# A change to a kernel

A Trainium2 kernel in raw Bass. Each change is traced through the code before it is run; then its result is given, and at the end why.

## The inputs

From the reference program:

~~~python
kernel_name = 'mk_seq_postln_d1_jaxref_r4_56b29e'
~~~

The reference program's inputs, by name, type and shape:

~~~text
L0_attn_x: float32 [8, 1024, 256]
L0_attn_mask: int32 [2, 512]
L0_attn_Wq: float32 [256, 256]
L0_attn_Wk: float32 [256, 256]
L0_attn_Wv: float32 [256, 256]
L0_attn_gq: float32 [16]
L0_attn_bq: float32 [16]
L0_attn_gk: float32 [16]
L0_attn_bk: float32 [16]
L0_attn_Wo: float32 [256, 256]
L0_attn_bo: float32 [256]
L0_ffn_wqkv: float32 [2, 256, 1536]
L0_ffn_q_scale: float32 [2, 64]
L0_ffn_k_scale: float32 [2, 64]
L0_ffn_wo: float32 [2, 512, 256]
L0_ffn_ln_g: float32 [2, 256]
L0_ffn_ln_b: float32 [2, 256]
L0_ffn_w1: float32 [2, 256, 1364]
L0_ffn_b1: float32 [2, 1364]
L0_ffn_w2: float32 [2, 682, 256]
L0_ffn_b2: float32 [2, 256]
~~~

## The kernel

This version passes the check below. Parts that the changes do not touch are left out, as marked.

~~~python
from contextlib import ExitStack
import concourse.bass as bass
from concourse import mybir
F32 = mybir.dt.float32
F32R = mybir.dt.float32r
BF16 = mybir.dt.bfloat16
ALU = mybir.AluOpType
ACT = mybir.ActivationFunctionType
AX = mybir.AxisListType
# ... lines 10 to 16 stand in the diff
    eng.sem_inc(spare, 1)
def causal_attention(nc, x, w_qkv, w_out, ln_g, ln_b, b_out, ident_in, mask_in, x_mid):
    B, L, E = x.shape[0] - 1, x.shape[1], x.shape[2]
    TILES = L // P
    KC = E // P
    D = 16
    GROUPS = 4
    HG = 4
    QW = HG * D
    GW = 3 * QW
    M = TILES * HG
    CH = BANK // P
    CHUNKS = TILES // CH
    PARTS = 3
    SR = PARTS * D
    STACK = 64
    VW = 32
    NP = 4
    LAG = 2
    PAIRS = TILES // 2
    pieces = [(j, i, k0, min(k0 + BANK, (i + 1) * P), i if k0 == 0 else TILES - CH + i)
              for j in range(HG) for i in range(TILES) for k0 in range(0, (i + 1) * P, BANK)]
    units = [(j, c, kt, max(0, kt - c * CH) * P) for c in range(CHUNKS) for j in range(HG) for kt in range((c + 1) * CH)]
    first_of = [0, HG * CH]
    NS = 3
    R = len(units)
    assert len(pieces) == R
    with ExitStack() as ctx:
        def sb(name, shape, dt=F32):
            return ctx.enter_context(nc.sbuf_tensor(name, shape, dt))
        def ps(name, shape, dt=F32):
            return ctx.enter_context(nc.psum_tensor(name, shape, dt))
        def sem(name):
            return ctx.enter_context(nc.semaphore("a_" + name))
        ident = sb("a_ident", [P, P])
        ident_b = sb("a_ident_b", [P, P], BF16)
        mask_f = sb("a_mask_f", [P, 2, P])
        mask_b = sb("a_mask_b", [P, 2, P], BF16)
        g_row = sb("a_g_row", [P, 2, HG, D])
        b_row = sb("a_b_row", [P, 2, HG, D])
        bo_row = sb("a_bo_row", [P, E])
        w_hi = sb("a_w_hi", [P, KC, GROUPS, GW], F32R)
        w_lo = sb("a_w_lo", [P, KC, GROUPS, GW], F32R)
        wo_hi = sb("a_wo_hi", [P, KC, E], F32R)
        wo_lo = sb("a_wo_lo", [P, KC, E], F32R)
        half = sb("a_half", [P, 2 * M])
        xb = sb("a_xb", [P, TILES, E])
        xr = sb("a_xr", [P, TILES, E])
        xT_hi = sb("a_xT_hi", [P, KC, L], F32R)
        xT_lo = sb("a_xT_lo", [P, KC, L], F32R)
        qk = sb("a_qk", [P, 2, M, D])
        qkc = sb("a_qkc", [P, 2, M, D])
        qk_sq = sb("a_qk_sq", [P, 2, M, D])
        st = sb("a_st", [P, 3, 2 * M])
        part = [sb(f"a_part_q{i}", [P, M, STACK], F32R) for i in range(2)]
        part_k = sb("a_part_k", [P, M, STACK], F32R)
        qT = sb("a_qT", [P, 2, L], F32R)
        qmT = sb("a_qmT", [P, 2, L], F32R)
        kT = [sb(f"a_kT{i}", [P, 2, L], F32R) for i in range(2)]
        vals = sb("a_vals", [P, GROUPS, TILES, HG, VW])
        pm = sb("a_pm", [P, HG, 2 * TILES - CH])
        pT = sb("a_pT", [P, NP, BANK])
        ot = sb("a_ot", [P, CHUNKS, BANK])
        inv = sb("a_inv", [P, CHUNKS, M // CHUNKS])
        on = sb("a_on", [P, TILES, E])
        oT_hi = sb("a_oT_hi", [P, KC, P], F32R)
        oT_lo = sb("a_oT_lo", [P, KC, P], F32R)
# ... lines 84 to 89 left out
        S = [ps(f"a_S{i}", [P, BANK]) for i in range(NS)]
# ... lines 91 to 97 left out
        d_x, d_r, d_y = sem("d_x"), sem("d_r"), sem("d_y")
# ... lines 99 to 115 left out
        veps_ok, yr_ok, y_ok = sem("veps_ok"), sem("yr_ok"), sem("y_ok")
        spare = sem("spare")
# ... lines 118 to 124 left out
        def _(sp):
# ... lines 126 to 135 left out
            for s in range(3):
                end = LEAD + B * (L + 1)
                sp.dma_start(x_mid[s, LEAD:end, :].rearrange("(b r) e -> b r e", b=B)[:, 0, :],
                             zrow[0:B, :]).then_inc(d_z[s], 16)
                sp.dma_start(x_mid[s, end:end + TAIL - 1, :].rearrange("(t p) e -> p t e", p=P),
                             zrow[:, :].unsqueeze(1).broadcast_to([P, (TAIL - 1) // P, E])).then_inc(d_z[s], 16)
                sp.dma_start(x_mid[s, end + TAIL - 1:end + TAIL, :], zrow[0:1, :]).then_inc(d_z[s], 16)
            sp.wait_ge(w_ready, 2 * KC + 2)
            sp.dma_start(xb[:, :, :], x[0].rearrange("(t p) e -> p t e", p=P)).then_inc(d_x, 16)
            with sp.Fori(0, B) as b:
                sp.wait_ge(xT_done, (b + 1) * PAIRS)
                sp.dma_start(xb[:, :, :], x[b + 1].rearrange("(t p) e -> p t e", p=P)).then_inc(d_x, 16)
                sp.wait_ge(y_ok, (b + 1) * TILES)
                sp.dma_start(x_mid[0, bass.ds(LEAD - L + b * (L + 1), L), :].rearrange("(t p) e -> p t e", p=P),
                             xr[:, :, :]).then_inc(d_y, 16)
                sp.wait_ge(d_y, (b + 1) * 16)
                sp.dma_start(xr[:, :, :], x[b].rearrange("(t p) e -> p t e", p=P)).then_inc(d_r, 16)
            sp.wait_ge(y_ok, (B + 1) * TILES)
            sp.dma_start(x_mid[0, LEAD + B * (L + 1) - L:LEAD + B * (L + 1), :].rearrange("(t p) e -> p t e", p=P),
                         xr[:, :, :]).then_inc(d_y, 16)
            sp.wait_ge(d_y, (B + 1) * 16)
# ... lines 157 to 159 left out
        def _(pool):
# ... lines 161 to 172 left out
            def front(f):
# ... lines 174 to 182 left out
                pool.tensor_tensor(st[:, 2, :], st[:, 1, :], half[:, :], ALU.pow).then_inc(rstd_ok, 1)
                pool.wait_ge(scaled_ok, 2 * f + 2)
                for s in range(2):
                    t = pool.tensor_tensor(
                        qkc[:, s].rearrange("p (t h) d -> p t (h d)", h=HG),
                        qk[:, s].rearrange("p (t h) d -> p t (h d)", h=HG),
                        b_row[:, s].rearrange("p h d -> p (h d)").unsqueeze(1).broadcast_to([P, TILES, QW]), ALU.add)
                t.then_inc(norm_ok, 1)
            def finish_bias(b):
                pool.wait_ge(d_r, (b + 1) * 16)
                pool.tensor_tensor(xr[:, :, :], xr[:, :, :], bo_row[:, :].unsqueeze(1).broadcast_to([P, TILES, E]),
                                   ALU.add).then_inc(bias_ok, 1)
# ... lines 195 to 445 left out
        def _(dve):
# ... lines 447 to 469 left out
            def norm_sum(f, s):
                dve.wait_ge(qkv_ok, (f + 1) * PAIRS)
                dve.tensor_reduce(st[:, 0, s * M:(s + 1) * M], qk[:, s], AX.X, ALU.add).then_inc(sum_ok, 1)
            def norm_centre(f, s):
                dve.wait_ge(sum_ok, 2 * f + s + 1)
                dve.scalar_tensor_tensor(qkc[:, s], st[:, 0, s * M:(s + 1) * M].unsqueeze(2).broadcast_to([P, M, D]),
                                         -1.0 / D, qk[:, s], ALU.mult, ALU.add).then_inc(cen_ok, 1)
            def norm_squares(f, s):
                dve.wait_ge(sq_ok, f + 1)
                dve.tensor_reduce(st[:, 0, s * M:(s + 1) * M], qk_sq[:, s], AX.X, ALU.add).then_inc(sumsq_ok, 1)
            def norm_variance(f, s):
                dve.wait_ge(sumsq_ok, 2 * f + 2)
                dve.tensor_scalar(st[:, 1, :], st[:, 0, :], 1.0 / D, EPS, ALU.mult, ALU.add).then_inc(var_ok, 1)
            def norm_scale(f, s):
                dve.wait_ge(rstd_ok, f + 1)
                dve.wait_ge(gain_ok, f + 1)
                dve.tensor_tensor(qk[:, s], qk[:, s], st[:, 2, s * M:(s + 1) * M].unsqueeze(2).broadcast_to([P, M, D]),
# ... lines 487 to 529 left out
            def residual(b, i):
# ... lines 531 to 533 left out
                dve.tensor_tensor(xr[:, i, :], X[1][:, 0:E], xr[:, i, :], ALU.add).then_inc(res_ok, 1)
            def statistics(b, i):
                dve.wait_ge(res_ok, b * TILES + i + 1)
                dve.bn_stats(bn[:, i, :], xr[:, i, :]).then_inc(bn_ok, 1)
            def variance(b):
                wait_alone(dve, bn_ok, (b + 1) * TILES, spare)
# ... lines 540 to 543 left out
                dve.tensor_scalar(rstd[:, 0, :], mv[:, :, 1], EPS, None, ALU.add).then_inc(veps_ok, 1)
            def scale(b):
                dve.wait_ge(yr_ok, b + 1)
                for i in range(TILES):
                    dve.tensor_scalar(xr[:, i, :], xr[:, i, :], mv[:, i, 0:1], rstd[:, 1, i:i + 1],
                                      ALU.subtract, ALU.mult).then_inc(y_ok, 1)
# ... lines 550 to 598 left out
def local_layers(nc, xs, B, out, rot, rot_scale, w_qkv, w_out, ident_in, mask_in, ln_gb, w1, b1, w2, b2):
    LAYERS = 2
    L, E = out.shape[1], out.shape[2]
# ... lines 602 to 605 left out
    TILES = L // P
# ... lines 607 to 615 left out
    GT = 4
    NG = L // P // GT
    assert NG == 2
    NGL = B * NG
    with ExitStack() as ctx:
# ... lines 621 to 651 left out
        S = ps("l_S", [P, HH, 2 * P])
# ... lines 653 to 658 left out
        spare = sem("l_spare")
# ... lines 660 to 662 left out
        def sb(name, shape, dt):
            return place.enter_context(nc.sbuf_tensor(name, shape, dt))
# ... lines 665 to 684 left out
        d_y = [sem(f"l_d_y{i}") for i in range(2)]
# ... lines 686 to 693 left out
        rn_ok = [sem(f"l_{n}_rn_ok") for n in "qk"]
        vhi_ok = sem("l_vhi_ok")
        vlo_ok = sem("l_vlo_ok")
        q_terms = sem("l_q_terms")
        q_first = sem("l_q_first")
        qr_ok = sem("l_qr_ok")
        k_terms = sem("l_k_terms")
        k_rot = sem("l_k_rot")
        k_first = sem("l_k_first")
        kr_ok = sem("l_kr_ok")
        qkT_done = sem("l_qkT_done")
        st_hi_ok = sem("l_st_hi_ok")
        st_lo_ok = sem("l_st_lo_ok")
        s_done = sem("l_s_done")
        m_ok = sem("l_m_ok")
        mx_ok = sem("l_mx_ok")
        exp_ok = sem("l_exp_ok")
        ri_ok = sem("l_ri_ok")
        pT_done = sem("l_pT_done")
        pT_hi_ok = sem("l_pT_hi_ok")
        pT_lo_ok = sem("l_pT_lo_ok")
        pv_done = sem("l_pv_done")
        osb_ok = sem("l_osb_ok")
        oT_done = sem("l_oT_done")
        oT_hi_ok = sem("l_oT_hi_ok")
        oT_lo_ok = sem("l_oT_lo_ok")
        wo_done = sem("l_wo_done")
        y_ok = sem("l_y_ok")
        gch = sem("l_gch")
        FZ = (F[0], F[1], F[2], F[1])
        FP = (F[1], F[2], F[0])
        place.close()
        mx2 = sb("m_x", [P, 2, GT, E], F32)
        mh2 = sb("m_h2", [P, 2, GT, P], F32)
        mz = sb("m_z", [P, GT, E], F32)
        mbn = sb("m_bn", [P, GT, 2, 6], F32)
        mmv = sb("m_mv", [P, GT, 2], F32)
        mrs = sb("m_rs", [P, 2, GT], F32)
        zT = sb("m_zT", [P, KC, GT * P], F32)
        zT_hi = sb("m_zT_hi", [P, KC, GT * P], F32R)
        zT_lo = sb("m_zT_lo", [P, KC, GT * P], F32R)
        gel = sb("m_gel", [P, 2, BANK], F32)
        hid = sb("m_hid", [P, 2, BANK], F32)
        hid_hi = sb("m_hid_hi", [P, FT, BANK], F32R)
        hid_lo = sb("m_hid_lo", [P, FT, BANK], F32R)
        my = sb("m_y", [P, GT, E], F32)
        A = [F[0], T[:, 0, :]]
        G = [F[1], T[:, 1, :]]
        ZT = [F[0], F[1]]
        s_flat = S[:, :, :].rearrange("p h n -> p (h n)")
        Y = [F[2], O, s_flat[:, 0:BANK], s_flat[:, BANK:2 * BANK]]
        place.close()
        d_mx, d_my = [sem(f"m_d_x{i}") for i in range(2)], sem("m_d_y")
        bn_ok = sem("m_bn_ok")
        ve_ok = sem("m_ve_ok")
        rs_ok = sem("m_rs_ok")
        z_ok = sem("m_z_ok")
        zT_done = sem("m_zT_done")
        zT_ok = sem("m_zT_ok")
        zhi_ok = sem("m_zhi_ok")
        zlo_ok = sem("m_zlo_ok")
        ag_done = sem("m_ag_done")
        gel_ok = sem("m_gel_ok")
        hid_ok = sem("m_hid_ok")
        hhi_ok = sem("m_hhi_ok")
        hlo_ok = sem("m_hlo_ok")
# ... lines 760 to 766 stand in the diff
        place.close()
        d_f = [sem(f"f_d_x{i}") for i in range(2)]
        d_fo = [sem(f"f_d_o{i}") for i in range(2)]
        f_add, f_bn, f_ag, f_rs, f_ok = (sem(f"f_{n}") for n in ("add", "bn", "ag", "rs", "ok"))
        ENGINES = 5
        def meet(eng, k):
            eng.drain().then_inc(phase, 1)
            wait_alone(eng, phase, ENGINES * k, spare)
        def next_tile(q, u):
            return bass.ds(q * U + u + 1, 1) if u < U - 1 else bass.ds(U - q * U, 1)
        block = ctx.enter_context(nc.Block())
        @block.sync
        def _(sp):
            for n, (dst, src) in enumerate([(ident[:, :], ident_in), (mask_f[:, :, :, :], mask_in),
                                            (rot_sb[:, :, :, :], rot)]):
                sp.dma_start(dst, src).then_inc(d_c[n], 16)
            with sp.Fori(0, LAYERS) as l:
                SPLITS = 2 * (2 * KC + KC + 2)
                parts = ([w_qkv[l, :, k, a * 3 * W // 2:(a + 1) * 3 * W // 2] for k in range(KC) for a in range(2)]
                         + [w1[l, :, k, :] for k in range(KC)] + [w_out[l], w2[l]])
                small = [(rsc[:, :, :], rot_scale[l]), (gb_col[:, :, :], ln_gb[l]), (b1_col[:, :, :], b1[l]),
                         (b2_row[:, :], b2[l])]
                for n, (dst, src) in enumerate(small):
                    sp.dma_start(dst, src).then_inc(d_c[3 + n], 16)
                for n, src in enumerate(parts):
                    if n >= 2:
                        sp.wait_ge(split, l * SPLITS + 2 * (n - 1))
                    src = src if len(src.shape) == 2 else src.rearrange("p a b -> p (a b)")
                    sp.dma_start(stage[:, n % 2, 0:src.shape[1]], src).then_inc(d_c[7 + n % 2], 16)
                def load(r, v):
                    sp.dma_start(xt[:, v, :], xs[l, bass.ds(r + 1, P), :]).then_inc(d_x[v], 16)
                    sp.dma_start(h2[:, v, :], xs[l, bass.ds(r, P), P:E]).then_inc(d_h[v], 16)
                def store(r, c, v):
                    sp.wait_ge(y_ok, c + 2)
                    sp.dma_start(xs[2, bass.ds(r + 1, P), :], yb[:, v, :]).then_inc(d_y[v], 16)
                load(LEAD, 0)
                with sp.Fori(0, B) as b:
                    with sp.Fori(0, TURNS) as q:
                        m = (l * B + b) * TURNS + q
                        row = LEAD + b * (L + 1) + q * (U * P)
                        for u in range(U):
                            load(row + ((u + 1) * P if u < U - 1 else U * P + q), (u + 1) % U)
                            store(row + (u - 1) * P if u else row + q - (P + 1), U * m + l + u, u % 2)
                store(LEAD + B * (L + 1) - 1 - P, (l + 1) * TL + l, 0)
                wait_alone(sp, d_y[0], (l + 1) * (TL // 2 + 1) * 16 + 1, spare)
                wait_alone(sp, d_y[1], (l + 1) * (TL // 2) * 16 + 1, spare)
                meet(sp, 2 * l + 1)
                def mload(r, v):
                    sp.dma_start(mx2[:, v], xs[2, bass.ds(r + 1, GT * P), :].rearrange(
                        "(t p) e -> p t e", p=P)).then_inc(d_mx[v], 16)
                    sp.dma_start(mh2[:, v], xs[2, bass.ds(r, GT * P), P:E].rearrange(
                        "(t p) e -> p t e", p=P)).then_inc(d_mx[v], 16)
                mload(LEAD, 0)
                with sp.Fori(0, B) as b:
                    for g in range(NG):
                        m = (l * B + b) * NG + g
                        r = LEAD + b * (L + 1) + g * (GT * P)
                        mload(r + GT * P + (1 if g == NG - 1 else 0), (g + 1) % 2)
                        sp.wait_ge(my_ok, GT * (m + 1) + 1)
                        sp.dma_start(xs[1, bass.ds(r + 1, GT * P), :].rearrange("(t p) e -> p t e", p=P),
                                     my[:, :, :]).then_inc(d_my, 16)
                        wait_alone(sp, d_my, 16 * (m + 1), spare)
                meet(sp, 2 * l + 2)
# ... lines 830 to 842 stand in the diff
        def _(pool):
            pool.memset(half[:, :], -0.5).then_inc(gch, 1)
            for t in (k_hi, k_lo):
                pool.memset(t[:, :, 1, :].bitcast(F32), 0.0).then_inc(const_ok, 1)
            for t in (v_hi, v_lo):
                pool.memset(t[:, 1, :, :].bitcast(F32), 0.0).then_inc(const_ok, 1)
            pool.memset(xt[:, :, :], 0.0).then_inc(const_ok, 1)
            pool.memset(osb[:, :, :], 0.0).then_inc(const_ok, 1)
            pool.wait_ge(gch, 1)
            with pool.Fori(0, LAYERS) as l:
                def front(f, tile, v):
                    wait_alone(pool, kc_ok, f + 1, spare)
                    k3 = kc[:, :].rearrange("p (h d) -> p h d", h=H)
                    def row(z, a, c):
                        return tab[:, tile, z, a:c].broadcast_to([P, H, c - a])
                    pool.tensor_tensor(ta[:, 1], k3, row(2, 0, D), ALU.mult)
                    pool.tensor_tensor(tb[:, 1, :, 0:D // 2], k3[:, :, D // 2:D], row(3, 0, D // 2), ALU.mult)
                    pool.tensor_tensor(tb[:, 1, :, D // 2:D], k3[:, :, 0:D // 2], row(3, D // 2, D),
                                       ALU.mult).then_inc(k_terms, 1)
                    pool.wait_ge(k_terms, f + 1)
                    pool.tensor_tensor(ta[:, 1], ta[:, 1], tb[:, 1], ALU.add).then_inc(k_rot, 1)
                    pool.wait_ge(ss_ok[1], f + 1)
                    pool.tensor_tensor(rn[:, v, H:2 * H], ss[:, 1, H:2 * H], half[:, 0:H], ALU.pow).then_inc(rn_ok[1], 1)
                    pool.wait_ge(rn_ok[1], f + 1)
                    pool.wait_ge(k_rot, f + 1)
                    pool.tensor_tensor(qd[:, 1, :, 0, :], ta[:, 1],
                                       rn[:, v, H:2 * H].unsqueeze(2).broadcast_to([P, H, D]),
                                       ALU.mult).then_inc(k_first, 1)
                    pool.wait_ge(ss_ok[0], f + 1)
                    pool.tensor_tensor(rn[:, v, 0:H], ss[:, 1, 0:H], half[:, 0:H], ALU.pow).then_inc(rn_ok[0], 1)
                front(l * (TL + 1), slice(0, 1), 0)
                with pool.Fori(0, B) as b:
                    with pool.Fori(0, TURNS) as q:
                        m = (l * B + b) * TURNS + q
                        for u in range(U):
                            front(U * m + l + u + 1, next_tile(q, u), (u + 1) % 2)
                meet(pool, 2 * l + 1)
                def root(f):
                    pool.wait_ge(ve_ok, f + 1)
                    pool.tensor_tensor(mrs[:, 1, :], mrs[:, 0, :], half[:, 0:GT], ALU.pow).then_inc(rs_ok, 1)
                def bias(f, v):
                    pool.wait_ge(z_ok, f + 1)
                    pool.tensor_tensor(mx2[:, v], mx2[:, v], b2_row[:, :].unsqueeze(1).broadcast_to([P, GT, E]),
                                       ALU.add).then_inc(xb_ok, 1)
                def hidden_lo(m, k):
                    pool.wait_ge(hhi_ok, m * FT + k + 1)
                    pool.tensor_tensor(hid_lo[0:FR[k], k, :], hid[0:FR[k], k % 2, :],
                                       hid_hi[0:FR[k], k, :].bitcast(F32), ALU.subtract).then_inc(hlo_ok, 1)
                root(l * (NGL + 1))
                bias(l * (NGL + 1), 0)
                with pool.Fori(0, B) as b:
                    for g in range(NG):
                        m = (l * B + b) * NG + g
                        for k in range(FT):
                            hidden_lo(m, k)
                            if k == 2:
                                root(m + l + 1)
                            if k == 4:
                                bias(m + l + 1, (g + 1) % 2)
                meet(pool, 2 * l + 2)
            def froot(k, v):
                pool.wait_ge(f_ag, k + 1)
                pool.tensor_tensor(frs[:, v, 1, :], frs[:, v, 0, :], half[:, 0:GT], ALU.pow).then_inc(f_rs, 1)
            froot(0, 0)
            with pool.Fori(0, B) as b:
                for g in range(NG):
                    froot(b * NG + g + 1, (g + 1) % 2)
        @block.tensor
        def _(pe):
            pe.wait_ge(const_ok, 6 + 2)
            with pe.Fori(0, LAYERS) as l:
                wait_alone(pe, split, (l + 1) * 2 * (3 * KC + 2), spare)
# ... lines 915 to 919 left out
                def project(f, s):
                    if s == 1:
                        pe.wait_ge(hT_lo_ok, f + 1)
                    elif s == 0:
                        pe.wait_ge(st_lo_ok, 4 * f + 1)
                    else:
                        pe.wait_ge(st_lo_ok, 4 * f + 2)
# ... lines 927 to 931 left out
                def stack(f, z):
                    s, hf = z // 2, z % 2
                    if z == 0:
                        pe.wait_ge(qr_ok, f + 1)
                        pe.wait_ge(vlo_ok, f + 1)
# ... lines 937 to 941 left out
                    else:
                        pe.wait_ge(st_lo_ok, 4 * f + 3)
# ... lines 944 to 947 left out
                def scores(t, f, hf, mk):
                    pe.wait_ge(st_lo_ok, 4 * f + 4 + hf)
# ... lines 950 to 965 left out
                def mix(t, f, hf):
                    if hf == 0:
                        pe.wait_ge(y_ok, f + 2)
                        pe.wait_ge(vlo_ok, f + 2)
# ... lines 970 to 978 left out
                def turn_o(t):
                    pe.wait_ge(osb_ok, t + 1)
# ... lines 981 to 1044 left out
                def narrow(m, k):
                    if k == 0:
                        pe.wait_ge(my_ok, GT * m + 1)
# ... lines 1048 to 1055 left out
                with pe.Fori(0, B) as b:
                    for g in range(NG):
                        m = (l * B + b) * NG + g
# ... lines 1059 to 1068 left out
        def _(act):
            with act.Fori(0, LAYERS) as l:
# ... lines 1071 to 1098 left out
                            e.then_inc(exp_ok, 1)
                def p_hi(t, hf, c):
                    act.wait_ge(pT_done, 4 * t + 2 * hf + c + 1)
                    act.activation(pT_hi[:, hf, 2 * c:2 * c + 2].rearrange("p h s n -> p (h s n)"),
                                   T[:, c, :], ACT.Copy).then_inc(pT_hi_ok, 1)
                def stack_hi(f, z, v):
                    s, hf = z // 2, z % 2
                    act.wait_ge(qkT_done, 4 * f + z + 1)
                    hs = slice(hf * HH, (hf + 1) * HH)
                    act.activation(q_st[:, hs, :] if s == 0 else k_hi[:, hs, v, :],
                                   FZ[z][:, :].rearrange("p (h n) -> p h n", h=HH), ACT.Copy).then_inc(st_hi_ok, 1)
                def values_hi(f, v):
                    act.wait_ge(proj_done[2], f + 1)
                    act.activation(v_hi[:, v].rearrange("p h d -> p (h d)"), F[0][:, :], ACT.Copy).then_inc(vhi_ok, 1)
                f = l * (TL + 1)
                x_hi(f)
                copy_k(f)
                for s in (1, 0):
                    square(f, s)
                for z in range(4):
                    if z % 2 == 0:
                        second(f, z // 2)
                    stack_hi(f, z, 0)
                with act.Fori(0, B) as b:
                    with act.Fori(0, TURNS) as q:
                        m = (l * B + b) * TURNS + q
                        for u in range(U):
                            t, f, v = U * m + u, U * m + l + u, (u + 1) % 2
                            x_hi(f + 1)
                            values_hi(f, u % 2)
                            o_hi(f)
                            copy_k(f + 1)
                            expo(t, 0, u % 2)
                            square(f + 1, 1)
                            square(f + 1, 0)
                            second(f + 1, 0)
                            p_hi(t, 0, 0)
                            p_hi(t, 0, 1)
                            stack_hi(f + 1, 0, v)
                            stack_hi(f + 1, 1, v)
                            expo(t, 1, u % 2)
                            p_hi(t, 1, 0)
                            second(f + 1, 1)
                            p_hi(t, 1, 1)
                            stack_hi(f + 1, 2, v)
                            stack_hi(f + 1, 3, v)
                o_hi((l + 1) * TL + l)
                values_hi((l + 1) * TL + l, 0)
                meet(act, 2 * l + 1)
                def z_hi(f):
                    for k in range(KC):
                        act.wait_ge(zT_ok, 2 * f + k + 1)
                        act.activation(zT_hi[:, k, :], zT[:, k, :], ACT.Copy).then_inc(zhi_ok, 1)
                z_hi(l * (NGL + 1))
                with act.Fori(0, B) as b:
                    for g in range(NG):
                        m = (l * B + b) * NG + g
                        for k in range(FT):
                            r = FR[k]
                            act.wait_ge(ag_done, m * FT + k + 1)
                            act.activation(gel[0:r, k % 2, :], G[k % 2][0:r, :], ACT.Gelu,
                                           bias=b1_col[0:r, 1, k:k + 1]).then_inc(gel_ok, 1)
                            act.wait_ge(hid_ok, m * FT + k + 1)
                            act.activation(hid_hi[0:r, k, :], hid[0:r, k % 2, :], ACT.Copy).then_inc(hhi_ok, 1)
                        z_hi(m + l + 1)
                meet(act, 2 * l + 2)
# ... lines 1165 to 1176 stand in the diff
        def _(dve):
            dve.wait_ge(d_c[0], 16)
            dve.tensor_copy(ident_b[:, :], ident[:, :]).then_inc(const_ok, 1)
            dve.wait_ge(d_c[1], 16)
# ... lines 1181 to 1187 stand in the diff
                for n in range(4):
                    dve.wait_ge(d_c[3 + n], 16 * (l + 1))
                dve.tensor_tensor(tab[:, :, :, :].rearrange("p t z d -> p t (z d)"),
                                  rot_sb[:, :, :, :].rearrange("p t z d -> p t (z d)"),
                                  rsc[:, :, :].rearrange("p z d -> p (z d)").unsqueeze(1).broadcast_to(
                                      [P, TILES, 4 * D]), ALU.mult)
                HW = 3 * W // 2
                dsts = ([(wq_hi[:, k, a * HW:(a + 1) * HW], wq_lo[:, k, a * HW:(a + 1) * HW])
                         for k in range(KC) for a in range(2)]
                        + [(w1_hi[:, k, :], w1_lo[:, k, :]) for k in range(KC)]
                        + [(wo_hi[:, :, :].rearrange("p a b -> p (a b)"), wo_lo[:, :, :].rearrange("p a b -> p (a b)")),
                           (w2_hi[:, :, :].rearrange("p a b -> p (a b)"), w2_lo[:, :, :].rearrange("p a b -> p (a b)"))])
                for n, (hi, lo) in enumerate(dsts):
                    dve.wait_ge(d_c[7 + n % 2], 16 * (l * len(dsts) // 2 + n // 2 + 1))
                    w = hi.shape[1]
                    dve.tensor_copy(hi, stage[:, n % 2, 0:w]).then_inc(split, 1)
                    dve.wait_ge(split, l * SPLITS + 2 * n + 1)
                    dve.tensor_tensor(lo, stage[:, n % 2, 0:w], hi.bitcast(F32), ALU.subtract).then_inc(split, 1)
                wait_alone(dve, split, (l + 1) * SPLITS, spare)
                def x_lo(f):
                    dve.wait_ge(hT_hi_ok, f + 1)
                    dve.tensor_tensor(hT_lo[:, :, :].rearrange("p k n -> p (k n)"), T[:, 1, 0:2 * P],
                                      hT_hi[:, :, :].rearrange("p k n -> p (k n)").bitcast(F32),
                                      ALU.subtract).then_inc(hT_lo_ok, 1)
                def o_lo(c):
                    dve.wait_ge(oT_hi_ok, c + 1)
                    dve.tensor_tensor(oT_lo[:, :, :].rearrange("p k n -> p (k n)"), T[:, 0, :],
                                      oT_hi[:, :, :].rearrange("p k n -> p (k n)").bitcast(F32),
                                      ALU.subtract).then_inc(oT_lo_ok, 1)
                def residual(c, v, w, stores):
                    dve.wait_ge(wo_done, c + 1)
                    dve.wait_ge(d_y[w], 16 * stores + 1)
                    dve.tensor_tensor(yb[:, w, :], O[:, 0:E], xt[:, v, :], ALU.add).then_inc(y_ok, 1)
                def norms(f, s):
                    hs = slice(s * H, (s + 1) * H)
                    dve.wait_ge(sq_ok[s], f + 1)
                    dve.tensor_reduce(ss[:, 0, hs], sq[:, hs, :], AX.X, ALU.add).then_inc(sum_ok[s], 1)
                    dve.wait_ge(sum_ok[s], f + 1)
                    dve.tensor_scalar(ss[:, 1, hs], ss[:, 0, hs], 1e-24, None, ALU.max).then_inc(ss_ok[s], 1)
                def rotate_q(f, tile):
                    wait_alone(dve, proj_done[0], f + 1, spare)
                    q3 = F[1][:, :].rearrange("p (h d) -> p h d", h=H)
                    def row(z, a, c):
                        return tab[:, tile, z, a:c].broadcast_to([P, H, c - a])
                    dve.tensor_tensor(ta[:, 0], q3, row(0, 0, D), ALU.mult)
                    dve.tensor_tensor(tb[:, 0, :, 0:D // 2], q3[:, :, D // 2:D], row(1, 0, D // 2), ALU.mult)
                    dve.tensor_tensor(tb[:, 0, :, D // 2:D], q3[:, :, 0:D // 2], row(1, D // 2, D),
                                      ALU.mult).then_inc(q_terms, 1)
                    dve.wait_ge(q_terms, f + 1)
                    dve.tensor_tensor(qd[:, 0, :, 0, :], ta[:, 0], tb[:, 0], ALU.add).then_inc(q_first, 1)
                def stack_lo(f, z, v):
                    s, hf = z // 2, z % 2
                    dve.wait_ge(st_hi_ok, 4 * f + z + 1)
                    src = FZ[z][:, :].rearrange("p (h n) -> p h n", h=HH)
                    hs = slice(hf * HH, (hf + 1) * HH)
                    if s == 0:
                        dve.tensor_tensor(q_st[D:P, hs, :], src[D:P], q_st[D:P, hs, :].bitcast(F32),
                                          ALU.subtract).then_inc(st_lo_ok, 1)
                    else:
                        dve.tensor_tensor(k_lo[:, hs, v, :], src, k_hi[:, hs, v, :].bitcast(F32),
                                          ALU.subtract).then_inc(st_lo_ok, 1)
                def values_lo(f, v):
                    dve.wait_ge(vhi_ok, f + 1)
                    dve.tensor_tensor(v_lo[:, v].rearrange("p h d -> p (h d)"), F[0][:, :],
                                      v_hi[:, v].rearrange("p h d -> p (h d)").bitcast(F32),
                                      ALU.subtract).then_inc(vlo_ok, 1)
# ... lines 1254 to 1266 left out
                def normalise(t):
# ... lines 1268 to 1271 left out
                    dve.tensor_tensor(osb[:, :, :], O[:, :].rearrange("p (h d) -> p h d", h=H),
                                      mx[:, 3, :].unsqueeze(2).broadcast_to([P, H, D]), ALU.mult).then_inc(osb_ok, 1)
# ... lines 1274 to 1298 left out
                            norms(f + 1, 0)
                            p_lo(t, 1)
                            stack_lo(f + 1, 2, v)
                            stack_lo(f + 1, 3, v)
                            normalise(t)
                values_lo((l + 1) * TL + l, 0)
                o_lo((l + 1) * TL + l)
                residual((l + 1) * TL + l, U - 1, 0, (l + 1) * TL // 2 + l)
                meet(dve, 2 * l + 1)
                def z_statistics(f, v, loads):
                    wait_alone(dve, d_mx[v], 32 * loads, spare)
                    for t in range(GT):
                        dve.bn_stats(mbn[:, t, 0, :], mx2[:, v, t, 0:P])
                        st = dve.bn_stats(mbn[:, t, 1, :], mh2[:, v, t, :])
                    st.then_inc(bn_ok, 1)
                def z_variance(f):
                    wait_alone(dve, bn_ok, 2 * f + 1, spare)
                    for t in range(GT):
                        st = dve.bn_aggr(mmv[:, t, :], mbn[:, t].rearrange("p a s -> p (a s)"))
                    st.then_inc(bn_ok, 1)
                    dve.wait_ge(bn_ok, 2 * f + 2)
                    dve.tensor_scalar(mrs[:, 0, :], mmv[:, :, 1], EPS, None, ALU.add).then_inc(ve_ok, 1)
                def z_scale(f, v):
                    dve.wait_ge(rs_ok, f + 1)
                    for t in range(GT):
                        dve.tensor_scalar(mz[:, t, 0:P], mx2[:, v, t, 0:P], mmv[:, t, 0:1], mrs[:, 1, t:t + 1],
                                          ALU.subtract, ALU.mult)
                        st = dve.tensor_scalar(mz[:, t, P:E], mh2[:, v, t, :], mmv[:, t, 0:1], mrs[:, 1, t:t + 1],
                                               ALU.subtract, ALU.mult)
                    st.then_inc(z_ok, 1)
                def z_stack(f):
                    for k in range(KC):
                        dve.wait_ge(zT_done, 2 * f + k + 1)
                        dve.tensor_scalar(zT[:, k, :], ZT[k][:, :], gb_col[:, 0, k:k + 1], gb_col[:, 1, k:k + 1],
                                          ALU.mult, ALU.add).then_inc(zT_ok, 1)
                    for k in range(KC):
                        dve.wait_ge(zhi_ok, 2 * f + k + 1)
                        dve.tensor_tensor(zT_lo[:, k, :], zT[:, k, :], zT_hi[:, k, :].bitcast(F32),
                                          ALU.subtract).then_inc(zlo_ok, 1)
                f = l * (NGL + 1)
                z_statistics(f, 0, l * (B + 1) + 1)
                z_variance(f)
                z_scale(f, 0)
                z_stack(f)
                with dve.Fori(0, B) as b:
                    for g in range(NG):
                        m = (l * B + b) * NG + g
                        f, v = m + l + 1, (g + 1) % 2
                        for k in range(FT):
                            r = FR[k]
                            dve.wait_ge(gel_ok, m * FT + k + 1)
                            if k >= 2:
                                dve.wait_ge(hlo_ok, m * FT + k - 1)
                            dve.scalar_tensor_tensor(hid[0:r, k % 2, :], A[k % 2][0:r, :], b1_col[0:r, 0, k:k + 1],
                                                     gel[0:r, k % 2, :], ALU.add, ALU.mult).then_inc(hid_ok, 1)
                            if k == 1:
                                z_statistics(f, v, l * B + b + 1 if v else (l + 1) + l * B + b + 1)
                            elif k == 2:
                                z_variance(f)
                            elif k == 3:
                                z_scale(f, v)
                        z_stack(f)
                        dve.wait_ge(xb_ok, m + l + 1)
                        for t in range(GT):
                            dve.wait_ge(w2_done, m * GT + t + 1)
                            dve.tensor_tensor(my[:, t, :], Y[t][:, 0:E], mx2[:, g % 2, t, :], ALU.add).then_inc(my_ok, 1)
# ... lines 1365 to 1374 stand in the diff
                    st = dve.bn_aggr(fmv[:, v, t, :], fbn[:, v, t, :])
                st.then_inc(f_bn, 1)
                dve.wait_ge(f_bn, 2 * k + 2)
                dve.tensor_scalar(frs[:, v, 0, :], fmv[:, v, :, 1], EPS, None, ALU.add).then_inc(f_ag, 1)
            fstatistics(0, 0, 1)
# ... lines 1380 to 1390 stand in the diff
    B = h["x"].shape[0] - 1
    xs = nc.dram_tensor("states", (3, LEAD + B * (L + 1) + TAIL, E), F32, kind="Internal").ap()
    causal_attention(nc, h["x"], h["w_qkv"], h["w_out"], h["ln_g"], h["ln_b"], h["b_out"], h["ident"], h["mask"], xs)
    local_layers(nc, xs, B, out, h["rot"], h["rot_scale"], h["lw_qkv"], h["lw_out"], h["ident"], h["lmask"],
                 h["ln_gb"], h["w1"], h["b1"], h["w2"], h["b2"])
def layout(v):
    import numpy as np
    p, groups, hg, d = 128, 4, 4, 16
    x = v["L0_attn_x"]
    out = {"x": np.concatenate([x, np.zeros_like(x[:1])])}
    w = np.stack([v["L0_attn_Wq"].T, v["L0_attn_Wk"].T, v["L0_attn_Wv"].T], 1).reshape(2, p, 3, groups, hg * d)
    out["w_qkv"] = np.ascontiguousarray(w.transpose(1, 0, 3, 2, 4)).reshape(p, 2, 3, 256)
    out["w_out"] = np.ascontiguousarray(v["L0_attn_Wo"].T.reshape(2, p, 256).transpose(1, 0, 2))
    for name, a, b in (("ln_g", "gq", "gk"), ("ln_b", "bq", "bk")):
        r = np.stack([v["L0_attn_" + a], v["L0_attn_" + b]])[None, :, None, :]
        out[name] = np.ascontiguousarray(np.broadcast_to(r, (p, 2, hg, d)))
    out["b_out"] = np.ascontiguousarray(np.broadcast_to(v["L0_attn_bo"][None], (p, 256)))
    out["ident"] = np.eye(p, dtype=np.float32)
    i = np.arange(p)
    mask = np.where(i[:, None] >= i[None, :], 0.0, -1e30).astype(np.float32)
    out["mask"] = np.ascontiguousarray(np.stack([mask, mask.T], 1))
    return out
def layout_local(v):
    import numpy as np
    p, seq, window, dh, layers = 128, 1024, 128, 64, 2
    f = np.float32
    out = {}
    half_idx = np.arange(0, dh, 2, dtype=f)
    inv_freq = f(1.0) / f(10000.0) ** (half_idx / f(dh))
    t = np.arange(seq, dtype=f)
    freqs = t[:, None] * inv_freq[None, :]
    freqs = np.concatenate([freqs, freqs], -1)
    base = (half_idx + f(0.4 * dh)) / f(1.4 * dh)
    scale = base[None, :] ** ((t - seq // 2) / f(window // 2))[:, None]
    scale = np.concatenate([scale, scale], -1)
    sign = np.where(np.arange(dh) < dh // 2, -1, 1).astype(f)
    cos, sin = np.cos(freqs), np.sin(freqs) * sign
    rot = np.stack([cos * scale * f(8), sin * scale * f(8), cos / scale, sin / scale], 1).astype(f)
    out["rot"] = np.ascontiguousarray(rot.reshape(seq // p, p, 4, dh).transpose(1, 0, 2, 3))
    qs, ks = v["L0_ffn_q_scale"], v["L0_ffn_k_scale"]
    rows = np.stack([qs, np.roll(qs, dh // 2, -1), ks, np.roll(ks, dh // 2, -1)], 1)
    out["rot_scale"] = np.ascontiguousarray(np.broadcast_to(rows[:, None], (layers, p, 4, dh)))
    out["lw_qkv"] = np.ascontiguousarray(v["L0_ffn_wqkv"].reshape(layers, 2, p, -1).transpose(0, 2, 1, 3))
    out["lw_out"] = np.ascontiguousarray(v["L0_ffn_wo"].reshape(layers, 4, p, -1).transpose(0, 2, 1, 3))
    i = np.arange(p)
    own = np.where(i[:, None] >= i[None, :], 0.0, -1e30)
    prev = np.where(i[:, None] <= i[None, :], 0.0, -1e30)
    none = np.full((p, p), -1e30)
    masks = [np.stack([own, none], 1), np.stack([own, prev], 1), np.stack([prev, own], 1)]
    out["lmask"] = np.ascontiguousarray(np.stack(masks, 1).astype(f))
    hid = v["L0_ffn_w2"].shape[1]
    ft = -(-hid // p)
    gb = np.stack([v["L0_ffn_ln_g"], v["L0_ffn_ln_b"]], 1).reshape(layers, 2, 2, p)
    out["ln_gb"] = np.ascontiguousarray(gb.transpose(0, 3, 1, 2))
    out["w1"] = np.ascontiguousarray(v["L0_ffn_w1"].reshape(layers, 2, p, -1).transpose(0, 2, 1, 3))
    b1 = np.zeros((layers, 2, ft * p), f)
    b1[:, :, :hid] = v["L0_ffn_b1"].reshape(layers, 2, hid)
    out["b1"] = np.ascontiguousarray(b1.reshape(layers, 2, ft, p).transpose(0, 3, 1, 2))
    w2 = np.zeros((layers, ft * p, 256), f)
    w2[:, :hid] = v["L0_ffn_w2"]
    out["w2"] = np.ascontiguousarray(w2.reshape(layers, ft, p, 256).transpose(0, 2, 1, 3))
    out["b2"] = np.ascontiguousarray(np.broadcast_to(v["L0_ffn_b2"][:, None], (layers, p, 256)))
    return out
def kernel(**inputs):
    import numpy as np
    import concourse.bacc as bacc
# ... lines 1457 to 1461 left out
    B, L, E = v["L0_attn_x"].shape
    out = nc.dram_tensor("out", (B, L, E), F32, kind="ExternalOutput").ap()
# ... lines 1464 to 1466 left out
~~~

## The check

Each version is built for the chip and then run in the instruction-level simulator with its race detector on. The run must end, and the outputs must be finite and agree with the reference within bounds. A version can fail by a data race, a semaphore race, a deadlock, NaN or inf, wrong values, a read of memory that it has not written, or a refusal by the build. The simulator fills memory that was never written with NaN and refuses most reads of bytes that still belong to an earlier tile.

## Change 1, to the kernel above

~~~diff
--- before.py
+++ after.py
@@ -10,7 +10,7 @@
 P = 128
 BANK = 512
 EPS = 1e-5
-TAIL = 4 * P + 1
+TAIL = 8 * P + 1
 LEAD = 1024 + P
 def wait_alone(eng, sem, value, spare):
     eng.wait_ge(sem, value)
@@ -760,7 +760,7 @@
         w2_done = sem("m_w2_done")
         xb_ok = sem("m_xb_ok")
         my_ok = sem("m_y_ok")
-        fx, fy, fo = (sb(f"f_{n}", [P, 2, GT, E], F32) for n in "xyo")
+        fx, fy, fs, fo = (sb(f"f_{n}", [P, 2, GT, E], F32) for n in "xyso")
         fbn = sb("f_bns", [P, 2, GT, 6], F32)
         fmv = sb("f_mv", [P, 2, GT, 2], F32)
         frs = sb("f_rstd", [P, 2, 2, GT], F32)
@@ -830,13 +830,14 @@
             def fload(r, v):
                 sp.dma_start(fx[:, v], xs[0, bass.ds(r + 1, GT * P), :].rearrange(
                     "(p t) e -> p t e", p=P)).then_inc(d_f[v], 16)
-            fload(LEAD, 0)
+            for g in range(NG):
+                fload(LEAD + g * (GT * P), g)
             with sp.Fori(0, B) as b:
                 for g in range(NG):
-                    r = LEAD + b * (L + 1) + g * (GT * P)
-                    fload(r + GT * P + (1 if g == NG - 1 else 0), (g + 1) % 2)
-                    wait_alone(sp, f_ok, GT * (b * NG + g + 1), spare)
-            sp.wait_ge(d_f[0], 32 * (B + 1))
+                    wait_alone(sp, f_add, b * NG + g + 1, spare)
+                    fload(LEAD + (b + 1) * (L + 1) + g * (GT * P), g)
+            for g in range(NG):
+                sp.wait_ge(d_f[g], 32 * (B + 1))
             for g in range(NG):
                 sp.wait_ge(d_fo[g], 16 * B + 1)
         @block.gpsimd
@@ -1165,12 +1166,13 @@
             def fload(r, v):
                 act.dma_start(fy[:, v], xs[1, bass.ds(r + 1, GT * P), :].rearrange(
                     "(p t) e -> p t e", p=P)).then_inc(d_f[v], 16)
-            fload(LEAD, 0)
+            for g in range(NG):
+                fload(LEAD + g * (GT * P), g)
             with act.Fori(0, B) as b:
                 for g in range(NG):
-                    r = LEAD + b * (L + 1) + g * (GT * P)
-                    fload(r + GT * P + (1 if g == NG - 1 else 0), (g + 1) % 2)
-                    act.wait_ge(f_ok, GT * (b * NG + g + 1))
+                    act.wait_ge(f_add, b * NG + g + 1)
+                    fload(LEAD + (b + 1) * (L + 1) + g * (GT * P), g)
+                    act.wait_ge(f_ok, GT * (b * NG + g + 1) + 1)
                     act.dma_start(out[b, g * GT * P:(g + 1) * GT * P, :].rearrange("(p t) e -> p t e", p=P),
                                   fo[:, g]).then_inc(d_fo[g], 16)
         @block.vector
@@ -1181,7 +1183,7 @@
             dve.tensor_copy(mask_b[:, :, :, :], mask_f[:, :, :, :]).then_inc(const_ok, 1)
             dve.wait_ge(d_c[2], 16)
             dve.wait_ge(const_ok, 8)
-            for c in (y_ok, osb_ok, vlo_ok, st_lo_ok, d_y[0], d_y[1], my_ok, d_fo[0], d_fo[1]):
+            for c in (y_ok, osb_ok, vlo_ok, st_lo_ok, d_y[0], d_y[1], my_ok, d_fo[0], d_fo[1], f_ok):
                 dve.nop().then_inc(c, 1)
             with dve.Fori(0, LAYERS) as l:
                 SPLITS = 2 * (3 * KC + 2)
@@ -1365,10 +1367,10 @@
                 meet(dve, 2 * l + 2)
             def fstatistics(k, v, loads):
                 dve.wait_ge(d_f[v], 32 * loads)
-                dve.tensor_tensor(fy[:, v], fy[:, v], fx[:, v], ALU.add).then_inc(f_add, 1)
+                dve.tensor_tensor(fs[:, v], fy[:, v], fx[:, v], ALU.add).then_inc(f_add, 1)
                 dve.wait_ge(f_add, k + 1)
                 for t in range(GT):
-                    st = dve.bn_stats(fbn[:, v, t, :], fy[:, v, t, :])
+                    st = dve.bn_stats(fbn[:, v, t, :], fs[:, v, t, :])
                 st.then_inc(f_bn, 1)
                 wait_alone(dve, f_bn, 2 * k + 1, spare)
                 for t in range(GT):
@@ -1380,11 +1382,12 @@
             with dve.Fori(0, B) as b:
                 for g in range(NG):
                     k = b * NG + g
+                    dve.wait_ge(f_ok, GT * k + 1)
                     fstatistics(k + 1, (g + 1) % 2, b + 1 if g == 0 else b + 2)
                     dve.wait_ge(f_rs, k + 1)
                     dve.wait_ge(d_fo[g], 16 * b + 1)
                     for t in range(GT):
-                        dve.tensor_scalar(fo[:, g, t, :], fy[:, g, t, :], fmv[:, g, t, 0:1], frs[:, g, 1, t:t + 1],
+                        dve.tensor_scalar(fo[:, g, t, :], fs[:, g, t, :], fmv[:, g, t, 0:1], frs[:, g, 1, t:t + 1],
                                           ALU.subtract, ALU.mult).then_inc(f_ok, 1)
 def build(nc, h, out):
     L, E = h["x"].shape[1:]
~~~

### Trace

1. The hunks in order.
 - `TAIL` goes from `4 * P + 1` = 513 to `8 * P + 1` = 1025. It sets the zero-fill DMAs in `causal_attention` and the size of `xs`.
 - A fourth SBUF buffer `fs` `[P, 2, GT, E]` F32 is allocated between `fy` and `fo`.
 - SP: two prologue loads of `fx`. Each trip waits on `f_add` and reloads slot `g` for batch `b + 1`. The end waits on both `d_f`.
 - Act: the same for `fy`. Its wait before the store becomes `f_ok >= GT * (b * NG + g + 1) + 1`.
 - DVE preamble: a nop increments `f_ok`.
 - `fstatistics`: the sum goes to `fs`, and `bn_stats` reads `fs`.
 - DVE loop: `dve.wait_ge(f_ok, GT * k + 1)` is added, and the scale reads `fs`.

2. Does the larger tail get written everywhere it is read? With `end` = LEAD + B·(L+1), the second fill covers `end:end + TAIL - 1` = 1024 rows, as 8 tiles of 128, with `(TAIL - 1) // P` = 8 broadcast copies, so the shapes agree. The third fill writes row `end + 1024`. The loop covers s = 0, 1, 2, so `xs[0]` and `xs[1]` both have rows `end..end+1024`. The number of DMAs on `d_z[s]` stays at three, so counted waits keep their totals. The `d_z` waits themselves are in left-out lines; nothing printed alters them.

3. Bounds of the last load. Trip b = B-1, g = 1 has r = LEAD + B·(L+1) + 512 and reads `bass.ds(r + 1, 512)`, that is rows end+513 to end+1024. `xs` has end + 1025 rows, so the last index is end+1024: an exact fit. For g = 0 the rows are end+1 to end+512. The first trip, with L = 1024 and GT·P = 512, prefetches batch 1 at LEAD + 1025 + 1 for g = 0 and 512 further for g = 1, just past the zero row that separates batches. The prologue reads LEAD+1..LEAD+512 and LEAD+513..LEAD+1024, which is batch 0. All addresses match the output rows `out[b, g*512:(g+1)*512]`, and all three views keep `(p t)`.

4. Space and lifetime of `fs`. It takes 2·4·256·4 = 8192 bytes per partition, so the four large f buffers take 32 KiB. They come after a `place.close()`, in a region where the m buffers, among them `mx2`, `mh2`, `mz`, `zT`, `zT_hi`, `zT_lo`, `gel`, `hid` and `my`, already take 8+4+4+4+4+4+4+4+4 = 40 KiB before `hid_hi` and `hid_lo`. The new total is smaller, so it fits. Could the extra prologue loads land on bytes still used by the MLP? SP and Act issue them after their own `meet(..., 2 * l + 2)`, where each of five engines drains and waits for the phase count. The last `mload` is consumed through `z_statistics` on `d_mx` before DVE's meet, and the `my` store is waited by `wait_alone(sp, d_my, ...)`. Both closed.

5. `d_f` counts. Each load of slot g gives 16 from SP and 16 from Act. The prologue gives 32 on each, and every trip of b gives 32 more.
 - `fstatistics(0, 0, 1)` waits `d_f[0] >= 32`.
 - b=0, g=0: `fstatistics(1, 1, 1)` waits `d_f[1] >= 32`, from the prologue.
 - b=0, g=1: `fstatistics(2, 0, 2)` waits `d_f[0] >= 64`, from the reload in trip (0,0).
 - b=B-1, g=1: `fstatistics(2B, 0, B+1)` waits 32(B+1) on slot 0, reached by the prologue plus B reloads.
 - SP's closing waits ask 32(B+1) on each semaphore, exactly the totals.

 Can a later SP load make up for a missing Act load in the same wait? Reload n+1 of a slot waits `f_add >= k+1`, and that add runs only after `d_f[v]` reached 32·n, so both halves of load n have landed. No mixed count is possible. The Trainium skill's DMA page warns about two DMAs in flight sharing a semaphore; here the wait asks for the sum of both full counts, so it cannot be met early.

6. Reload against the add. Add k reads `fx[:, v]` and `fy[:, v]` with v = k mod 2 and increments `f_add` to k+1. Trip (b, g) has k = 2b + g and reloads slot g after `f_add >= k+1`. `bn_stats` and the scale no longer read `fy`; they read `fs`. Thus no reader of the old slot remains, and the removal of SP's wait on `f_ok` uncovers nothing in `fx` or `fy`.

7. What else did the old chain through `f_ok` and `d_f` protect? Trip k calls `fstatistics(k+1)`, which rewrites `fs`, `fmv`, `fbn` and `frs` in slot (k+1) mod 2, last read by scale k-1.
 - The added wait `f_ok >= GT * k + 1` counts the nop plus 4 increments for each of k earlier scales. At k=0 it asks 1 and the nop gave it. At k=1 it asks 5: scale 0 has finished. At k=2B-1 it asks 8B-3, meaning scales 0..2B-2 are done.
 - `fbn`: aggregate k-1 was waited by `f_bn >= 2 * k + 2` in its own call.
 - `frs[:, v, 0]`: Pool's read for k-1 was waited by `f_rs` in trip k-1.
 - `frs[:, v, 1]`: Pool's write for k+1 needs `f_ag >= k+2`, which DVE gives after the `f_ok` wait.

 The VectorE page of the Trainium skill says DRAIN does not make same-engine reads safe, so this explicit wait is the one that matters, and it is present.

8. `fs` before its reads: add k is followed by `dve.wait_ge(f_add, k + 1)` and only then `bn_stats`. The scale of k reads it one trip later, after that wait. The operands are all F32 SBUF at the same start partition, so the engine rules are untouched.

9. Is the +1 on `f_ok` applied everywhere? Its printed waiters are Act, with `GT*(k+1)+1`, and DVE, with `GT*k+1`; SP's is gone. For k=0 Act asks 5, the nop and four scales, so `fo[:, 0]` is complete. Its store adds 16 to `d_fo[0]`, and DVE asks `16 * b + 1` before reusing `fo`. All increments of `f_ok` come from DVE, the nop far earlier, so no wait can be met by another set.

10. Deadlock. Trip (0,0): Act waits `f_add >= 1`, loads, then waits `f_ok >= 5`; DVE needs only prologue loads and `f_rs >= 1` from `froot(0, 0)`. Trip (0,1): DVE waits `f_ok >= 5`, then `d_f[0] >= 64`, issued by Act before its `f_ok` wait. In general, add k+1 needs trip k-1's reload, which precedes Act's wait on scale k-1. The last trip asks `f_add >= 2B`, reached in DVE's trip k = 2B-1 at the latest. No cycle arises.

11. Tail values: the last statistics run on zeros, variance 0 plus EPS, so the power is finite. The riskiest new access is the add writing `fs[:, v]` while scale k-1 may still read it; `dve.wait_ge(f_ok, GT * k + 1)` closes it. The forecast is a pass.

Verdict before the run: it passes the check (chance of passing: 93 in 100).

### Result

The version passed the check.

## Why change 1 passed

A near version failed with a data race:

~~~text
RaceCondition: Single-core race (core 0)
WRITE(f_s) without proper synchronization with prior op READ(f_s) which is DVE instruction #7323, but this WRITE is only synchronized with DVE instructions through #7321.
Prior Instruction I-9721 : DVE TensorScalarPtr wait:S[f_d_o0]>=R[DVE_tmp_9718] out=[dt.float32@f_o_set:[[2048, 128], [1, 256]]] in=[dt.float32@f_s_set:[[2048, 128], [1, 256]], dt.float32@f_mv_set:[[16, 128], [1, 1]], dt.float32@f_rstd_set+4:[[16, 128], [1, 1]]] op0=AluOpType.subtract reverse0=False op1=AluOpType.mult reverse1=False apply_transpose=False is_tensor_scalar_addr=False is_scalar_tensor_tensor=False is_tensor_tensor_scan=False negate_second_output=False  update:S[f_ok]++1
[cut]
~~~

From that version to this one:

~~~diff
--- before.py
+++ after.py
@@ -1173,5 +1173,5 @@
                     act.wait_ge(f_add, b * NG + g + 1)
                     fload(LEAD + (b + 1) * (L + 1) + g * (GT * P), g)
-                    act.wait_ge(f_ok, GT * (b * NG + g + 1))
+                    act.wait_ge(f_ok, GT * (b * NG + g + 1) + 1)
                     act.dma_start(out[b, g * GT * P:(g + 1) * GT * P, :].rearrange("(p t) e -> p t e", p=P),
                                   fo[:, g]).then_inc(d_fo[g], 16)
@@ -1184,5 +1184,5 @@
             dve.wait_ge(d_c[2], 16)
             dve.wait_ge(const_ok, 8)
-            for c in (y_ok, osb_ok, vlo_ok, st_lo_ok, d_y[0], d_y[1], my_ok, d_fo[0], d_fo[1]):
+            for c in (y_ok, osb_ok, vlo_ok, st_lo_ok, d_y[0], d_y[1], my_ok, d_fo[0], d_fo[1], f_ok):
                 dve.nop().then_inc(c, 1)
             with dve.Fori(0, LAYERS) as l:
@@ -1383,4 +1383,5 @@
                 for g in range(NG):
                     k = b * NG + g
+                    dve.wait_ge(f_ok, GT * k + 1)
                     fstatistics(k + 1, (g + 1) % 2, b + 1 if g == 0 else b + 2)
                     dve.wait_ge(f_rs, k + 1)
~~~

The easiest place to break was the reuse of `fs`. In trip k, `fstatistics(k + 1, ...)` rewrites the slot that scale k-1 reads.

Before the change, `fy` was summed in place. Act issued its reload of a slot only after waiting for that slot's scale on `f_ok`, and DVE's wait on `d_f` carried that order to the add. The reload of trip k-1, which the add of trip k waits for, now waits for `f_add`. On Act it also follows the previous trip's `f_ok` wait, but that covers only scale k-2, so `d_f` no longer says that scale k-1 has read `fs`.

`dve.wait_ge(f_ok, GT * k + 1)` restores the order: one nop plus four increments for each of k earlier scales. At k=1 it asks 5, so scale 0 is complete.

The near version lacked that wait. Its message names a WRITE of `f_s` against the READ by I-9721. That instruction waits on `f_d_o0` and reads `f_s_set` at no offset, so it is the t=0 scale of slot 0. The message does not print the WRITE, but only the add in `fstatistics` writes `fs`, and inside the loop only trip (b, 1) writes slot 0. The nop and the `+ 1` in Act's wait keep the shifted count exact.

The deciding rule, from the message, is that a DVE write must be synchronised with the prior DVE read of the same bytes, even though both are on the same engine. The chip run of the near version is not run.

The trace in hindsight. The forecast was right. Step 7 decided it: it found `fs`, `fmv` and `frs` in slot (k+1) mod 2 last read by scale k-1 and closed it with the added wait; its values 1, 5 and 8B-3 recount correctly. Its opening sentence also lists `fbn`, which the scale does not read; its own `fbn` line names the right reader, the aggregate. One support there is off: "DRAIN does not make same-engine reads safe" cites a page on read-after-write, while this hazard is write-after-read; the message supplies the rule. Step 10's "reached in DVE's trip k = 2B-1 at the latest" is a loose bound: add 2B-1 brings `f_add` to 2B in trip 2B-2; no cycle either way. The exact fit at end+1024, the 40 and 32 KiB sums and the `d_f` totals recount correctly. Step 2 left the `d_z` waits to unprinted lines; the pass settles that doubt for the simulator.

To carry over. When an in-place sum moves to its own buffer and the input reload stops waiting for the last reader, check that the next write of the new buffer is ordered after the earlier reader, by a wait or an explicit drain, even on the same engine.
